# A change to a kernel

A Trainium2 kernel in raw Bass. Each change is traced through the code before it is run; then its result is given, and at the end why.

## The inputs

From the reference program:

~~~python
kernel_name = 'mk_gnn_resnorm_d4_gnn_r16_47c2c6'
~~~

The reference program's inputs, by name, type and shape:

~~~text
x: float32 [12500, 128]
src: int32 [200000]
dst: int32 [200000]
edge_type_8: int32 [200000]
edge_weight: float32 [200000]
L0_gnn_W1: float32 [128, 256]
L0_gnn_W2: float32 [256, 128]
L1_gnn_weight: float32 [4, 128, 128]
L1_gnn_w_comp: float32 [8, 4]
L1_gnn_root_weight: float32 [128, 128]
L1_gnn_bias: float32 [128]
L2_gnn_W: float32 [128, 128]
L2_gnn_b: float32 [128]
L3_gnn_W: float32 [128, 128]
L3_gnn_att_src: float32 [8, 16]
L3_gnn_att_dst: float32 [8, 16]
L3_gnn_bias: float32 [128]
~~~

## The kernel

This version passes the check below. Parts that the changes do not touch are left out, as marked.

~~~python
import numpy as np
from contextlib import ExitStack
import concourse.bass as bass
from concourse import mybir
F32 = mybir.dt.float32
I32 = mybir.dt.int32
ALU = mybir.AluOpType
ACT = mybir.ActivationFunctionType
AX = mybir.AxisListType
P = 128
N = 12500
E = 200000
D = 128
HID = 256
RELS, BASES = 8, 4
HEADS, CH = 8, 16
K = 8
GE = K * P
NG = -(-E // GE)
RING = 4
# ... lines 21 to 23 left out
EC = EB * P
# ... lines 25 to 27 left out
WIN = P
TILES = -(-N // P)
BT = 7
BW = BT * P
NB = TILES // BT
assert NB * BT == TILES and NB % 2 == 0
TAIL = N - (TILES - 1) * P
NPAD = (TILES + 1) * P
ROW5 = D + HEADS
COPIES = 4
assert K % COPIES == 0
PER_COPY = K // COPIES
TRASH = TILES * P
BIG = 1.0e30
# ... lines 42 to 48 stand in the diff
    sems = {}
    with ctx:
        def sb(name, shape, dt=F32):
            return ctx.enter_context(nc.sbuf_tensor(name, shape, dt))
        def sem(name):
            if name not in sems:
                sems[name] = ctx.enter_context(nc.semaphore(name))
            return sems[name]
        gcn_table = nc.dram_tensor("gcn_table", (NPAD, D), F32, kind="Internal").ap()
        rel_table = nc.dram_tensor("rel_table", (TILES * P * RELS, D), F32, kind="Internal").ap()
        hyp_table = nc.dram_tensor("hyp_table", (TILES * P, D), F32, kind="Internal").ap()
        att_table = nc.dram_tensor("att_table", (TILES * P, ROW5), F32, kind="Internal").ap()
        rows0 = nc.dram_tensor("rows0", (NPAD, D), F32, kind="Internal").ap()
        src_pad = nc.dram_tensor("src_pad", (NG * GE,), I32, kind="Internal").ap()
# ... lines 63 to 66 left out
        rows2 = nc.dram_tensor("rows2", (TILES * P, D), F32, kind="Internal").ap()
        rows3 = nc.dram_tensor("rows3", (TILES * P, D), F32, kind="Internal").ap()
        acc = sb("acc", [P, NPAD])
        state = sb("state", [P, NPAD])
        ring = sb("ring", [P, RING, K, ROW5])
        idx = sb("idx", [P, RING, K], I32)
        sel = sb("sel", [P, 2, K, WIN])
        srcT = sb("srcT", [P, EC])
        relT = sb("relT", [P, EC])
        dstT = sb("dstT", [P, EC])
        wT = sb("wT", [P, EC])
        startT = sb("startT", [P, EC])
        lastT = sb("lastT", [P, EC])
        dstrel = sb("dstrel", [P, EC])
# ... lines 81 to 87 stand in the diff
        ones = sb("ones", [P, P])
        first = sb("first", [P, P])
        lower = sb("lower", [P, P])
        node_of = sb("node_of", [P, NG])
# ... lines 92 to 97 left out
        rounds = sb("rounds", [1, 2], I32)
# ... lines 99 to 120 left out
        sq = sb("sq", [P, BW])
# ... lines 122 to 126 left out
        psum = ctx.enter_context(nc.psum_tensor("psum", [P, 8, 512], F32))
        def pblk(u):
            return psum[:, 2 * u:2 * u + 2, :].rearrange("p b c -> p (b c)")[:, 0:BW]
# ... lines 130 to 133 left out
        class Chain:
            def __init__(self, eng, name):
                self.eng, self.sem, self.n = eng, sem(name), 0
                self.off = 0
            def __call__(self, ins):
                ins.then_inc(self.sem, 1)
                self.n += 1
                self.eng.wait_ge(self.sem, self.off + self.n)
            def loop(self, it, per):
                self.off, self.per, self.n = it * per, per, 0
            def end(self):
                assert self.n == self.per, (self.n, self.per)
        for name in ("load", "copied", "made", "fin", "dve", "pe", "act", "pool", "issued",
                     "slot", "staged", "g0", "g1", "g2", "g3", "selected", "added",
                     "h1", "h1r", "proj", "projused", "tstored0", "tstored1",
                     "xin0", "xin1", "summed", "rowsT", "var", "sdev", "normed", "stored0",
# ... lines 150 to 156 stand in the diff
        def raw(i):
            return state[:, i * EC:(i + 1) * EC]
        def raw3(i):
            return raw(i).rearrange("r (b p) -> r b p", p=P)
        RS, RT, RD, RW, R5, R6, R7 = range(7)
        LISTS = ((RS, srcT), (R5, relT), (RD, dstT), (RW, wT), (R6, startT), (R7, lastT))
        QUARTERS = -(-EB // 4)
        with nc.Block() as block:
            @block.sync
            def _(sp):
                sp.wait_ge(sem("made"), 4)
                for i, a in ((RS, src), (RT, edge_type_8), (RD, dst), (RW, edge_weight)):
                    to = raw3(i) if i == RW else raw3(i).bitcast(I32)
# ... lines 170 to 213 left out
            def _(dve):
                made = sem("made")
                nc.vector.memset(raw3(RS).bitcast(I32)[:, EB - 1, :], 0)
                nc.vector.memset(raw3(RT).bitcast(I32)[:, EB - 1, :], 0).then_inc(made, 1)
                nc.vector.memset(raw3(RD).bitcast(I32)[:, EB - 1, :], N).then_inc(made, 1)
# ... lines 219 to 221 left out
                nc.vector.memset(acc[:, :], 0.0).then_inc(sem("act"), 1)
# ... lines 223 to 241 left out
                nc.vector.memset(sq[:, 0:1], 0.0).then_inc(sem("fin"), 1)
# ... lines 243 to 263 left out
                nc.vector.memset(sq[:, 1:2], 0.0).then_inc(sem("fin"), 1)
# ... lines 265 to 281 left out
                nc.vector.tensor_copy(WattT[:, :], psum[:, 4, 0:P]).then_inc(sem("act"), 1)
# ... lines 283 to 285 left out
            def _(pe):
# ... lines 287 to 305 left out
                nc.tensor.matmul(psum[:, 3, 0:1], ones[:, :], small[:, 0:1],
                                 start=True, stop=True).then_inc(sem("pe"), 1)
                nc.tensor.transpose(psum[:, 4, 0:P], Watt[:, 0:D], ident[:, :]).then_inc(sem("pe"), 1)
                pe.wait_ge(sem("act"), 2)
                nc.tensor.matmul(psum[:, 5, 0:2 * HEADS], WattT[:, :], attbd[:, :],
                                 start=True, stop=True).then_inc(sem("pe"), 1)
        fence()
        def round_setup(step, positions):
            with nc.Block() as block:
                @block.vector
                def _(dve):
                    c = Chain(dve, "dve")
# ... lines 318 to 324 stand in the diff
                    c(nc.vector.tensor_tensor(r3, g3, base[:, :].unsqueeze(2).to_broadcast([P, NG, K]),
                                              ALU.subtract))
                    c(nc.vector.memset(dstrel[:, CHUNKS:EC], -1.0))
                    if positions:
                        c(nc.vector.tensor_scalar(active[:, 0:1], iota_col[:, :], qround[:, :],
                                                  fast[:, :], ALU.is_equal, ALU.max))
                        c(nc.vector.tensor_scalar(active[:, 1:2], active[:, 0:1], 1.0, None,
                                                  ALU.subtract))
                        c(nc.vector.tensor_scalar(dstrel[:, :], dstrel[:, :], active[:, 0:1],
                                                  active[:, 1:2], ALU.mult, ALU.add))
                        c(nc.vector.tensor_scalar(qround[:, :], qround[:, :], 1.0, None, ALU.add))
                    if step:
                        c(nc.vector.tensor_scalar(wround[:, :], wround[:, :], float(step), None, ALU.add))
# ... lines 338 to 351 left out
        def gather_engines(block, table, list_T, width, more=0):
            def stage_index(n, u, act):
                act.wait_ge(sem("slot"), n + 1)
                nc.scalar.activation(idx[:, u, :], list_T[:, bass.ds(n * K, K)], ACT.Copy
                                     ).then_inc(sem("staged"), 1)
            @block.gpsimd
            def _(pool):
                def gather(n, u):
                    pool.wait_ge(sem("staged"), n + 1)
                    pool.sem_inc(sem("issued"), 1)
                    for k in range(K):
                        pool.indirect_dma_start(
                            out=ring[:, u, k, 0:width], out_offset=None, in_=table,
                            in_offset=bass.IndirectOffsetOnAxis(ap=idx[:, u, k:k + 1], axis=0)
                        ).then_inc(sem(f"g{u}"), 16)
                with pool.Fori(0, NG // RING) as it:
                    for u in range(RING):
                        gather(it * RING + u, u)
                for u in range(more):
                    gather(NG + u, u)
                for u in range(RING):
                    pool.wait_ge(sem(f"g{u}"), (NG // RING + (u < more)) * 16 * K)
                pool.dma_reset(range(sem("g0").num, sem("g3").num + 1))
            return stage_index
        def gather_pass(table, list_T, weights):
            with nc.Block() as block:
                stage_index = gather_engines(block, table, list_T, D)
# ... lines 379 to 384 left out
                def _(dve):
                    def select(n, v):
                        dve.wait_ge(sem("slot"), n + 3)
                        for k in range(K):
                            t = dstrel[:, bass.ds(n * K + k, 1)]
                            if weights is None:
                                ins = nc.vector.tensor_scalar(sel[:, v, k, :], iota_row[:, :], t, None,
                                                              ALU.is_equal)
                            else:
                                ins = nc.vector.tensor_scalar(sel[:, v, k, :], iota_row[:, :], t,
                                                              weights[:, bass.ds(n * K + k, 1)],
                                                              ALU.is_equal, ALU.mult)
                        ins.then_inc(sem("selected"), 1)
                    nc.vector.memset(sq[:, 0:1], 0.0).then_inc(sem("added"), 2)
                    select(0, 0)
                    with dve.Fori(0, NG // RING) as it:
                        for u in range(RING):
# ... lines 402 to 404 left out
                            dve.wait_ge(sem("slot"), n + RING + 1)
# ... lines 406 to 410 left out
                def _(pe):
                    pe.sem_inc(sem("slot"), RING)
                    with pe.Fori(0, NG // RING) as it:
                        for u in range(RING):
                            n = it * RING + u
                            pe.wait_ge(sem(f"g{u}"), it * (16 * K) + 16 * K)
                            pe.wait_ge(sem("selected"), n + 1)
# ... lines 418 to 422 left out
                            last.then_inc(sem("slot"), 1)
# ... lines 424 to 435 left out
        def pad_inputs():
            with nc.Block() as block:
                pad = NG * GE - E
                @block.vector
                def _(dve):
                    nc.vector.memset(tout[0:1, 0, 0:pad].bitcast(I32), 0).then_inc(sem("dve"), 1)
                    nc.vector.memset(tout[0:1, 1, 0:pad].bitcast(I32), N).then_inc(sem("dve"), 1)
                @block.sync
                def _(sp):
                    load = sem("load")
                    sp.dma_start(rows0[0:N, :], x).then_inc(load, 16)
                    sp.dma_start(rows0[N:NPAD - P, :], acc[0:NPAD - P - N, 0:D]).then_inc(load, 16)
                    for table in (rows0, gcn_table):
                        sp.dma_start(table[NPAD - P:NPAD, :], acc[:, 0:D]).then_inc(load, 16)
# ... lines 450 to 453 left out
                    for to, i in ((src_pad, 0), (dst_pad, 1)):
                        sp.dma_start(to[E:NG * GE].rearrange("(a n) -> a n", a=1),
                                     tout[0:1, i, 0:pad].bitcast(I32)).then_inc(load, 16)
# ... lines 457 to 469 left out
        def scatter_pass(table, parts):
            with nc.Block() as block:
# ... lines 472 to 484 left out
                def _(dve):
                    dve.sem_inc(sem("selected"), 1)
                    c = Chain(dve, "dve")
                    with dve.Fori(0, NG // 2) as it:
                        c.loop(it, 12)
                        for v in range(2):
                            n = it * 2 + v
                            cols = bass.ds(n * K, K)
# ... lines 493 to 497 left out
                            dve.wait_ge(sem("selected"), n + 1)
# ... lines 499 to 512 left out
                            nc.vector.tensor_tensor(sel[:, v, :, :], equal,
                                                    wT[:, cols].unsqueeze(2).to_broadcast([P, K, P]),
                                                    ALU.mult).then_inc(sem("selected"), 1)
                        c.end()
                @block.tensor
                def _(pe):
                    pe.sem_inc(sem("scaled"), 2)
                    with pe.Fori(0, NG // 2) as it:
                        for v in range(2):
                            n = it * 2 + v
                            pe.wait_ge(sem("selT"), n + 1)
                            pe.wait_ge(sem("msg"), n + 1)
# ... lines 525 to 529 left out
                            pe.wait_ge(sem("selected"), n + 2)
                            pe.wait_ge(sem("msg"), n + 2)
# ... lines 532 to 538 left out
                def _(act):
                    act.sem_inc(sem("msg"), 1)
                    act.sem_inc(sem("staged"), 1)
                    with act.Fori(0, NG // RING) as it:
                        for u in range(RING):
# ... lines 544 to 546 left out
                            nc.scalar.activation(msgs, psum[:, 0:2, :].rearrange("p b c -> p (b c)"),
                                                 ACT.Copy).then_inc(sem("msg"), 1)
                            act.wait_ge(sem("scaled"), n + 3)
                            act.wait_ge(sem("slot"), n + 1)
                            nc.scalar.activation(idx[:, u, :], sidxT[:, bass.ds(n * K, K)], ACT.Copy)
                            nc.scalar.activation(ring[:, u, :, 0:D],
                                                 psum[:, 2:4, :].rearrange("p b (k f) -> p (b k) f", f=D),
                                                 ACT.Copy).then_inc(sem("staged"), 1)
                @block.gpsimd
                def _(pool):
# ... lines 557 to 567 left out
                    pool.sem_inc(sem("slot"), RING - 1)
                    with pool.Fori(0, NG // RING) as it:
                        for u in range(RING):
                            n = it * RING + u
                            pool.wait_ge(sem("staged"), n + 2)
                            pool.sem_inc(sem("issued"), 1)
                            for k in range(K):
# ... lines 575 to 577 left out
                                pool.sem_inc(sem("slot" if k == K - 1 else "issued"), 1)
                                scatter(k % COPIES, ring[:, u, k, 0:D], idx[:, u, k:k + 1])
                    for r in range(COPIES):
                        pool.wait_ge(sem(f"g{r}"), (NG * PER_COPY + 1) * 16)
# ... lines 582 to 588 left out
        def sum_copies(parts, transposed):
            slot = state[:, 0:2 * COPIES * BW].rearrange("p (a r w) -> p a r w", a=2, r=COPIES)
# ... lines 591 to 642 left out
        def gcn_dense():
            with nc.Block() as block:
# ... lines 645 to 674 left out
                def _(dve):
                    dve.sem_inc(sem("projused"), 1)
                    with dve.Fori(0, NB // 2) as it:
                        for u in range(2):
# ... lines 679 to 681 left out
                            nc.vector.tensor_copy(xT[:, u, :], pblk(2)).then_inc(sem("projused"), 1)
# ... lines 683 to 695 left out
        def residual_norm(kind, res, store):
            with nc.Block() as block:
# ... lines 698 to 724 left out
                def _(act):
                    with act.Fori(0, NB // 2) as it:
                        for u in range(2):
                            b = it * 2 + u
                            if kind not in ("gcn", "hyp"):
                                act.wait_ge(sem("rowsT"), b + 1)
                                cols = bass.ds(b * BW, BW)
# ... lines 732 to 766 left out
                def _(dve):
                    per = {"gcn": 1, "rel": 1, "hyp": 1, "att": 4}[kind] + 3
                    dve.sem_inc(sem("summed"), 2)
                    c = Chain(dve, "dve")
                    with dve.Fori(0, NB // 2) as it:
                        c.loop(it, 2 * per)
                        for u in range(2):
# ... lines 774 to 812 left out
                            dve.sem_inc(sem("issued"), 1)
# ... lines 814 to 816 left out
                            dve.sem_inc(sem("issued"), 1)
# ... lines 818 to 830 left out
        def project(kind):
            with nc.Block() as block:
                @block.scalar
                def _(act):
                    with act.Fori(0, NB // 2) as it:
                        for u in range(2):
                            b = it * 2 + u
                            cols = bass.ds(b * BW, BW)
                            act.wait_ge(sem("rowsT"), b + 1)
                            nc.scalar.activation(stage[:, u, :], acc[:, cols], ACT.Copy
                                                 ).then_inc(sem("staged"), 1)
                            if kind == "rel":
                                act.wait_ge(sem("xTready"), b + 1)
                                nc.scalar.activation(state[:, cols], xT[:, u, :], ACT.Copy
                                                     ).then_inc(sem("saved"), 1)
                                for t in range(BT):
                                    n = it * (2 * BT) + (u * BT + t)
                                    act.wait_ge(sem("proj"), n + 1)
                                    act.wait_ge(sem(f"tstored{(u * BT + t) % 2}"),
                                                it * (16 * BT) + ((u * BT + t) // 2 * 16 + 16))
                                    nc.scalar.activation(tout[:, (u * BT + t) % 2, 0:512],
                                                         psum[:, 4 + 2 * ((u * BT + t) % 2), :], ACT.Copy
# ... lines 853 to 859 stand in the diff
                    pe.sem_inc(sem("rowsT"), 2)
                    with pe.Fori(0, NB // 2) as it:
                        for u in range(2):
                            b = it * 2 + u
# ... lines 864 to 866 left out
                            for t in range(BT):
                                last = nc.tensor.transpose(pblk(0)[:, t * P:(t + 1) * P],
                                                           stage[:, u, t * P:(t + 1) * P], ident[:, :])
# ... lines 870 to 903 left out
                def _(dve):
# ... lines 905 to 911 left out
                    with dve.Fori(0, NB // 2) as it:
                        for u in range(2):
# ... lines 914 to 917 left out
                            nc.vector.tensor_copy(xT[:, u, :], pblk(0)).then_inc(sem("xTready"), 1)
                            dve.sem_inc(sem("issued"), 1)
# ... lines 920 to 1005 left out
        def row_factor(kind):
            with nc.Block() as block:
                @block.vector
                def _(dve):
# ... lines 1010 to 1022 left out
                    if kind == "log":
# ... lines 1024 to 1042 left out
                        c(nc.vector.tensor_tensor(f, f, y, ALU.add))
                    else:
# ... lines 1045 to 1048 left out
                        c(nc.vector.tensor_tensor(f, y, z, ALU.mult))
# ... lines 1050 to 1052 left out
                    nc.scalar.activation(rown[:, 0, :], rown[:, 0, :], ACT.Sqrt).then_inc(sem("sdev"), 1)
                    act.wait_ge(sem("var"), 2)
                    nc.scalar.activation(rown[:, 2, :], rown[:, 2, :], ACT.Ln if kind == "log" else ACT.Tanh
                                         ).then_inc(sem("sdev"), 1)
# ... lines 1057 to 1077 stand in the diff
            bT = psum[0:64, T_BANK, P:2 * P]
# ... lines 1079 to 1105 stand in the diff
                    def sel_out(n):
                        act.wait_ge(sem("selT"), n + 1)
# ... lines 1108 to 1135 stand in the diff
                        dve.wait_ge(sem("slot"), n + (RING - 1))
                        nc.vector.tensor_tensor(
                            sel[:, v, :, :], iota_row[:, :].unsqueeze(1).to_broadcast([P, K, WIN]),
                            dstrel[:, bass.ds(n * K, K)].unsqueeze(2).to_broadcast([P, K, WIN]),
                            ALU.is_equal).then_inc(sem("selected"), 1)
                    def stage_logits(n, u, count):
                        dve.wait_ge(sem(f"g{u}"), count)
                        dve.wait_ge(sem("vT"), n + 1)
                        nc.vector.tensor_copy(heads(logits), ring[:, u, :, D:ROW5])
                        nc.vector.tensor_copy(
                            heads(starts), startT[:, bass.ds(n * K, K)].unsqueeze(2).to_broadcast(
                                [P, K, HEADS])).then_inc(sem("vstage"), 1)
                    def scan(n):
                        dve.wait_ge(sem("bstage"), n + 1)
                        nc.vector.tensor_tensor_scan(runmax, starts_T, sT, -BIG, ALU.add, ALU.max
                                                     ).then_inc(sem("runmax"), 1)
                    def take_last(n, c):
                        dve.wait_ge(sem("runT"), n + 1)
                        last = lastT[:, bass.ds(n * K, K)]
                        nc.vector.tensor_tensor(runlast[:, :, 0:HEADS], heads(rB),
                                                last.unsqueeze(2).to_broadcast([P, K, HEADS]), ALU.mult)
                        nc.vector.tensor_copy(runlast[:, :, HEADS:HEADS + 1], last.unsqueeze(2)
                                              ).then_inc(sem("runlast"), 1)
                    def group_max(n, c):
                        dve.wait_ge(sem("nodemax"), n + 1)
                        c(nc.vector.tensor_scalar(absent, nM[:, :, HEADS], 1.0, BIG,
                                                  ALU.subtract, ALU.mult))
                        c(nc.vector.tensor_tensor(cand, nM[:, :, 0:HEADS],
# ... lines 1164 to 1286 stand in the diff
                @block.vector
                def _(dve):
                    c = Chain(dve, "dve")
                    for step in steps:
                        c(step())
            fence()
        def attention():
            start_rounds(positions=True)
            with nc.Fori(0, rounds_w()):
                small_steps(lambda: nc.vector.memset(qround[:, :], 0.0))
                with nc.Fori(0, nc.values_load(rounds[0:1, 1:2], min_val=1, max_val=P)):
# ... lines 1298 to 1312 left out
        if layers > 2:
            row_factor("log")
            project("hyp")
            segment_sum(hyp_table, srcT, wT)
            relu_rows()
            row_factor("exp")
            residual_norm("hyp", rows2, rows3 if layers > 3 else out)
        if layers > 3:
            small_steps(lambda: nc.vector.memset(state[0:STW, :], 0.0),
                        lambda: nc.vector.memset(state[ME:ME + HEADS, :], -BIG))
            project("att")
            attention()
            residual_norm("att", rows3, out)
LAYERS = 4
NAMES = ("x", "src", "dst", "edge_type_8", "edge_weight", "L0_gnn_W1", "L0_gnn_W2", "L1_gnn_weight",
         "L1_gnn_w_comp", "L1_gnn_root_weight", "L1_gnn_bias", "L2_gnn_W", "L2_gnn_b", "L3_gnn_W",
         "L3_gnn_att_src", "L3_gnn_att_dst", "L3_gnn_bias")
def kernel(**inputs):
# ... lines 1331 to 1334 left out
    for name in NAMES:
        a = np.ascontiguousarray(inputs[name])
        arrays["in_" + name] = a
        args.append(nc.dram_tensor("in_" + name, a.shape, mybir.dt.from_np(a.dtype),
# ... lines 1339 to 1342 left out
~~~

## The check

Each version is built for the chip and then run in the instruction-level simulator with its race detector on. The run must end, and the outputs must be finite and agree with the reference within bounds. A version can fail by a data race, a semaphore race, a deadlock, NaN or inf, wrong values, a read of memory that it has not written, or a refusal by the build. The simulator fills memory that was never written with NaN and refuses most reads of bytes that still belong to an earlier tile.

## Change 1, to the kernel above

~~~diff
--- before.py
+++ after.py
@@ -42,7 +42,9 @@
 EPS = 1e-5
 NEG = 0.2
 CLIP = float(np.float32(1.0 - 1e-7))
-AD, ME, DEN, STW = 0, 32, 64, 72
+ME, DEN, STW = 0, 8, 16
+AD = 32
+AHEAD = 2
 def gnn_kernel(nc, x, src, dst, edge_type_8, edge_weight, W1, W2, Vb, w_comp, root, bias1,
                W_hyp, b_hyp, W_att, att_src, att_dst, bias3, out, layers=4):
     ctx = ExitStack()
@@ -81,7 +83,7 @@
         sidxT = dstrel
         dbase = sb("dbase", [P, NG])
         base = sb("base", [P, NG])
-        base_i = sb("base_i", [1, NG], I32)
+        base_i = sb("base_i", [1, NG + AHEAD], I32)
         iota_row = sb("iota_row", [P, WIN])
         iota_col = sb("iota_col", [P, 1])
         ident = sb("ident", [P, P])
@@ -150,7 +152,7 @@
                      "xTready", "xTfree", "saved", "tA", "tB",
                      "winread", "winT", "targets", "fac", "rowcopy", "selT", "selTc", "atedge", "logit",
                      "ex", "msg", "summedE", "newrow", "newT", "wback",
-                     "vstage", "vT", "bstage", "runmax", "runT", "runlast", "nodemax", "mg"):
+                     "below", "vstage", "vT", "bstage", "runmax", "runT", "runlast", "nodemax", "mg"):
             sem(name)
         def edges(ap, row0, n):
             return ap[row0 * P:(row0 + n) * P]
@@ -318,7 +320,8 @@
                     c(nc.vector.tensor_scalar(small[:, 1:2], wround[:, :], slow[:, :], None, ALU.mult))
                     c(nc.vector.tensor_scalar(base[:, :], dbase[:, :], fast[:, :], small[:, 1:2],
                                               ALU.mult, ALU.add))
-                    c(nc.vector.tensor_copy(base_i[:, :], base[0:1, :]))
+                    c(nc.vector.tensor_copy(base_i[:, 0:NG], base[0:1, :]))
+                    c(nc.vector.memset(base_i[:, NG:NG + AHEAD], 0))
                     c(nc.vector.tensor_scalar(node_of[:, :], base[:, :], iota_col[:, :], None, ALU.add))
                     g3 = dstT[:, 0:CHUNKS].rearrange("p (g k) -> p g k", k=K)
                     r3 = dstrel[:, 0:CHUNKS].rearrange("p (g k) -> p g k", k=K)
@@ -853,7 +856,7 @@
                                                          ).then_inc(sem("tA"), 1)
                             if kind == "att":
                                 act.wait_ge(sem("proj"), b + 1)
-                                nc.scalar.activation(state[0:HEADS, cols], pblk(1)[0:HEADS, :], ACT.Copy
+                                nc.scalar.activation(state[AD:AD + HEADS, cols], pblk(1)[0:HEADS, :], ACT.Copy
                                                      ).then_inc(sem("saved"), 1)
                 @block.tensor
                 def _(pe):
@@ -1057,21 +1060,31 @@
             fence()
         flat = tout[:, :, :].rearrange("p a w -> p (a w)")
         sel_edge = flat[:, 0:GE].rearrange("p (k e) -> p k e", e=P)
-        logits = flat[:, GE:GE + K * HEADS]
-        starts = flat[:, GE + 64:GE + 128]
-        starts_T = flat[0:64, GE + 128:GE + 256]
-        runmax = flat[0:64, GE + 256:GE + 384]
-        runlast = flat[:, GE + 384:GE + 384 + K * 9].rearrange("p (k c) -> p k c", c=9)
-        cand = flat[:, GE + 456:GE + 520].rearrange("p (k h) -> p k h", h=HEADS)
-        absent = flat[:, GE + 520:GE + 528]
-        groupmax = flat[:, GE + 528:GE + 536]
-        scale = flat[:, GE + 536:GE + 544]
-        elog = flat[:, GE + 544:GE + 608]
-        elog2 = flat[:, GE + 608:GE + 672]
-        new_state = flat[:, GE + 672:GE + 672 + STW]
-        state_win = flat[0:STW, GE + 744:GE + 872]
+        spot = [GE]
+        def buf(width, parts=P):
+            spot[0] += width
+            assert spot[0] <= 2 * RELS * D
+            return flat[0:parts, spot[0] - width:spot[0]]
+        logits = buf(K * HEADS)
+        starts = buf(K * HEADS)
+        starts_T = buf(P, K * HEADS)
+        runmax = buf(P, K * HEADS)
+        runlast = buf(K * 9).rearrange("p (k c) -> p k c", c=9)
+        cand = buf(K * HEADS).rearrange("p (k h) -> p k h", h=HEADS)
+        absent = buf(K)
+        groupmax = buf(HEADS)
+        target = buf(4 * HEADS).rearrange("p (v c) -> p v c", v=2)
+        below = buf(2 * HEADS)
+        scale = buf(2 * HEADS)
+        elog = buf(K * HEADS)
+        elog2 = buf(K * HEADS)
+        new_state = buf(STW)
+        add_den = buf(HEADS)
+        state_win = buf(P, STW)
+        ad_win = buf(P, HEADS)
         acc_win = sq[:, 0:WIN]
         new_rows = sq[:, WIN:WIN + D]
+        add_rows = sq[:, 2 * WIN:2 * WIN + D]
         def attention_pass():
             T_BANK, N_BANK, S_BANK, A_BANK, X_BANK, O_BANK, Y_BANK = 0, 1, 2, 4, 5, 6, 7
             sT = psum[0:64, T_BANK, 0:P]
@@ -1079,27 +1092,27 @@
             rB = psum[:, T_BANK, 2 * P:2 * P + 64]
             nM = psum[:, N_BANK, 0:K * 9].rearrange("p (k c) -> p k c", c=9)
             sE = psum[:, S_BANK:S_BANK + 2, :].rearrange("p b c -> p (b c)")
-            wS = psum[:, A_BANK, 0:STW]
-            aE = psum[:, A_BANK, P:2 * P].rearrange("p (k c) -> p k c", c=16)
+            aE = psum[:, A_BANK, 0:P].rearrange("p (k c) -> p k c", c=2 * HEADS)
             xW = psum[:, X_BANK, 0:D]
+            wS = psum[:, X_BANK, D:D + STW]
+            wA = psum[:, X_BANK, 2 * D:2 * D + HEADS]
             oW = psum[:, O_BANK, 0:ROW5]
             yW = psum[:, Y_BANK, 0:P]
             yS = psum[0:STW, Y_BANK, P:2 * P]
             def heads(ap):
                 return ap.rearrange("p (k h) -> p k h", h=HEADS)
             with nc.Block() as block:
-                stage_index = gather_engines(block, att_table, srcT, ROW5, 1)
+                stage_index = gather_engines(block, att_table, srcT, ROW5, AHEAD)
                 @block.scalar
                 def _(act):
-                    def windows(n):
-                        b = act.value_load(base_i[0:1, bass.ds(n, 1)], min_val=0, max_val=N)
-                        act.wait_ge(sem("wback"), n + 1)
-                        act.wait_ge(sem("atedge"), n + 1)
-                        act.sem_inc(sem("issued"), 1)
+                    def base_of(n):
+                        return act.value_load(base_i[0:1, bass.ds(n, 1)], min_val=0, max_val=N)
+                    def logit_window(b):
+                        nc.scalar.activation(ad_win, state[AD:AD + HEADS, bass.ds(b, WIN)], ACT.Copy
+                                             ).then_inc(sem("winread"), 1)
+                    def sum_windows(b):
                         nc.scalar.activation(state_win, state[0:STW, bass.ds(b, WIN)], ACT.Copy)
-                        nc.scalar.activation(acc_win, acc[:, bass.ds(b, WIN)], ACT.Copy
-                                             ).then_inc(sem("winread"), 1)
-                        return b
+                        nc.scalar.activation(acc_win, acc[:, bass.ds(b, WIN)], ACT.Copy)
                     def starts_out(n):
                         act.wait_ge(sem("vT"), n + 2)
                         nc.scalar.activation(starts_T, bT, ACT.Copy).then_inc(sem("bstage"), 1)
@@ -1108,28 +1121,43 @@
                         act.wait_ge(sem("atedge"), n + 1)
                         nc.scalar.activation(sel_edge.rearrange("p k e -> p (k e)"), sE, ACT.Copy
                                              ).then_inc(sem("selTc"), 1)
-                    act.sem_inc(sem("wback"), 1)
-                    for u in range(RING - 1):
+                    def weights_of_edges(n, u):
+                        act.wait_ge(sem("logit"), n + 1)
+                        nc.scalar.activation(ring[:, u, :, D:ROW5], heads(elog), ACT.Exp
+                                             ).then_inc(sem("ex"), 1)
+                    for u in range(RING):
                         stage_index(u, u, act)
+                    logit_window(base_of(0))
                     starts_out(0)
                     sel_out(0)
+                    starts_out(1)
+                    act.wait_ge(sem("winT"), 1)
+                    act.sem_inc(sem("issued"), 1)
+                    sum_windows(base_of(0))
+                    logit_window(base_of(1))
+                    weights_of_edges(0, 0)
+                    sel_out(1)
                     with act.Fori(0, NG // RING) as it:
+                        at = [base_of(it * RING), base_of(it * RING + 1)]
                         for u in range(RING):
                             n = it * RING + u
-                            b = windows(n)
-                            act.wait_ge(sem("targets"), n + 1)
-                            nc.scalar.activation(scale, groupmax, ACT.Exp).then_inc(sem("fac"), 1)
-                            stage_index(n + (RING - 1), (u + RING - 1) % RING, act)
-                            starts_out(n + 1)
-                            act.wait_ge(sem("logit"), n + 1)
-                            nc.scalar.activation(ring[:, u, :, D:ROW5], heads(elog), ACT.Exp
-                                                 ).then_inc(sem("ex"), 1)
-                            sel_out(n + 1)
-                            act.wait_ge(sem("newT"), n + 2)
+                            at.append(base_of(n + 2))
+                            act.wait_ge(sem("below"), n + 1)
+                            nc.scalar.activation(scale, below, ACT.Exp).then_inc(sem("fac"), 1)
+                            stage_index(n + RING, u, act)
+                            starts_out(n + 2)
+                            weights_of_edges(n + 1, (u + 1) % RING)
+                            act.wait_ge(sem("newT"), n + 1)
                             act.sem_inc(sem("issued"), 1)
-                            nc.scalar.activation(acc[:, bass.ds(b, WIN)], yW, ACT.Copy)
-                            nc.scalar.activation(state[0:STW, bass.ds(b, WIN)], yS, ACT.Copy
+                            nc.scalar.activation(acc[:, bass.ds(at[u], WIN)], yW, ACT.Copy)
+                            nc.scalar.activation(state[0:STW, bass.ds(at[u], WIN)], yS, ACT.Copy
                                                  ).then_inc(sem("wback"), 1)
+                            act.wait_ge(sem("wback"), n + 1)
+                            act.wait_ge(sem("winT"), n + 2)
+                            act.sem_inc(sem("issued"), 1)
+                            sum_windows(at[u + 1])
+                            logit_window(at[u + 2])
+                            sel_out(n + 2)
                 @block.vector
                 def _(dve):
                     def select(n, v):
@@ -1164,123 +1192,168 @@
                                                   absent.unsqueeze(2).to_broadcast([P, K, HEADS]), ALU.add))
                         c(nc.vector.tensor_reduce(groupmax, cand.rearrange("p k h -> p h k"),
                                                   axis=AX.X, op=ALU.max))
+                    def node_values(n, v, c):
+                        dve.wait_ge(sem("winT"), n + 1)
+                        nc.vector.tensor_copy(target[:, v, 0:HEADS], wA)
+                        c(nc.vector.tensor_tensor(groupmax, groupmax, wA, ALU.add))
+                        nc.vector.scalar_tensor_tensor(out=target[:, v, HEADS:2 * HEADS], in0=groupmax,
+                                                       scalar=NEG, in1=groupmax, op0=ALU.mult,
+                                                       op1=ALU.max).then_inc(sem("targets"), 1)
+                    def edge_logits(n, u, c):
+                        dve.wait_ge(sem("atedge"), n + 2)
+                        c(nc.vector.tensor_tensor(heads(elog), ring[:, u, :, D:ROW5],
+                                                  aE[:, :, 0:HEADS], ALU.add))
+                        c(nc.vector.scalar_tensor_tensor(out=elog2, in0=elog, scalar=NEG, in1=elog,
+                                                         op0=ALU.mult, op1=ALU.max))
+                        c(nc.vector.tensor_tensor(heads(elog), heads(elog2), aE[:, :, HEADS:2 * HEADS],
+                                                  ALU.subtract))
+                        nc.vector.tensor_scalar(elog, elog, 0.0, None, ALU.min
+                                                ).then_inc(sem("logit"), 1)
+                    def messages(n, u):
+                        dve.wait_ge(sem("ex"), n + 1)
+                        nc.vector.tensor_tensor(
+                            ring[:, u, :, 0:D].rearrange("p k (h c) -> p k h c", c=CH),
+                            ring[:, u, :, 0:D].rearrange("p k (h c) -> p k h c", c=CH),
+                            ring[:, u, :, D:ROW5].unsqueeze(3).to_broadcast([P, K, HEADS, CH]),
+                            ALU.mult).then_inc(sem("msg"), 1)
                     c = Chain(dve, "dve")
-                    c(nc.vector.memset(new_state, 0.0))
-                    nc.vector.memset(elog2, 0.0).then_inc(sem("vT"), 1)
+                    dve.sem_inc(sem("vT"), 1)
                     select(0, 0)
                     stage_logits(0, 0, 16 * K)
                     scan(0)
                     take_last(0, c)
                     group_max(0, c)
-                    first_part = c.n
+                    node_values(0, 0, c)
+                    select(1, 1)
+                    stage_logits(1, 1, 16 * K)
+                    edge_logits(0, 0, c)
+                    scan(1)
+                    messages(0, 0)
+                    take_last(1, c)
+                    group_max(1, c)
+                    before = c.n
                     with dve.Fori(0, NG // RING) as it:
-                        per = 13
-                        c.off, c.per, c.n = it * (RING * per) + first_part, RING * per, 0
+                        per = 9
+                        c.off, c.per, c.n = it * (RING * per) + before, RING * per, 0
                         for u in range(RING):
                             n = it * RING + u
-                            w = (u + 1) % RING
-                            dve.wait_ge(sem("winT"), n + 1)
-                            dve.wait_ge(sem("atedge"), n + 1)
-                            dve.wait_ge(sem("newT"), n + 1)
-                            c(nc.vector.tensor_copy(new_state[:, AD:AD + HEADS], wS[:, AD:AD + HEADS]))
-                            c(nc.vector.tensor_tensor(groupmax, groupmax, new_state[:, AD:AD + HEADS],
-                                                      ALU.add))
-                            c(nc.vector.scalar_tensor_tensor(out=groupmax, in0=groupmax, scalar=NEG,
-                                                             in1=groupmax, op0=ALU.mult, op1=ALU.max))
-                            c(nc.vector.tensor_tensor(new_state[:, ME:ME + HEADS], groupmax,
-                                                      wS[:, ME:ME + HEADS], ALU.max))
-                            nc.vector.tensor_tensor(groupmax, wS[:, ME:ME + HEADS],
+                            v = u % 2
+                            node_values(n + 1, 1 - v, c)
+                            group = target[:, v, HEADS:2 * HEADS]
+                            c(nc.vector.tensor_tensor(new_state[:, ME:ME + HEADS], wS[:, ME:ME + HEADS],
+                                                      group, ALU.max))
+                            nc.vector.tensor_tensor(below[:, 0:HEADS], wS[:, ME:ME + HEADS],
+                                                    new_state[:, ME:ME + HEADS], ALU.subtract)
+                            nc.vector.tensor_tensor(below[:, HEADS:2 * HEADS], group,
                                                     new_state[:, ME:ME + HEADS], ALU.subtract
-                                                    ).then_inc(sem("targets"), 1)
-                            select(n + 1, (u + 1) % 2)
-                            stage_logits(n + 1, w, it * (16 * K) + (16 * K if u < RING - 1 else 32 * K))
-                            dve.wait_ge(sem("atedge"), n + 2)
-                            c(nc.vector.tensor_tensor(heads(elog), ring[:, u, :, D:ROW5],
-                                                      aE[:, :, 0:HEADS], ALU.add))
-                            c(nc.vector.scalar_tensor_tensor(out=elog2, in0=elog, scalar=NEG, in1=elog,
-                                                             op0=ALU.mult, op1=ALU.max))
-                            c(nc.vector.tensor_tensor(heads(elog), heads(elog2), aE[:, :, HEADS:16],
-                                                      ALU.subtract))
-                            nc.vector.tensor_scalar(elog, elog, 0.0, None, ALU.min
-                                                    ).then_inc(sem("logit"), 1)
-                            scan(n + 1)
-                            dve.wait_ge(sem("ex"), n + 1)
-                            nc.vector.tensor_tensor(
-                                ring[:, u, :, 0:D].rearrange("p k (h c) -> p k h c", c=CH),
-                                ring[:, u, :, 0:D].rearrange("p k (h c) -> p k h c", c=CH),
-                                ring[:, u, :, D:ROW5].unsqueeze(3).to_broadcast([P, K, HEADS, CH]),
-                                ALU.mult).then_inc(sem("msg"), 1)
-                            take_last(n + 1, c)
+                                                    ).then_inc(sem("below"), 1)
+                            select(n + 2, v)
+                            stage_logits(n + 2, (u + 2) % RING,
+                                         it * (16 * K) + (16 * K if u < RING - 2 else 32 * K))
                             dve.wait_ge(sem("slot"), n + (RING + 1))
                             dve.wait_ge(sem("fac"), n + 1)
-                            c(nc.vector.tensor_tensor(
+                            nc.vector.tensor_tensor(
                                 new_rows.rearrange("p (h c) -> p h c", c=CH),
                                 xW.rearrange("p (h c) -> p h c", c=CH),
-                                scale.unsqueeze(2).to_broadcast([P, HEADS, CH]), ALU.mult))
-                            c(nc.vector.tensor_tensor(new_rows, new_rows, oW[:, 0:D], ALU.add))
-                            c(nc.vector.tensor_tensor(new_state[:, DEN:DEN + HEADS],
-                                                      wS[:, DEN:DEN + HEADS], scale, ALU.mult))
+                                scale[:, 0:HEADS].unsqueeze(2).to_broadcast([P, HEADS, CH]), ALU.mult)
+                            nc.vector.tensor_tensor(
+                                add_rows.rearrange("p (h c) -> p h c", c=CH),
+                                oW[:, 0:D].rearrange("p (h c) -> p h c", c=CH),
+                                scale[:, HEADS:2 * HEADS].unsqueeze(2).to_broadcast([P, HEADS, CH]),
+                                ALU.mult)
                             nc.vector.tensor_tensor(new_state[:, DEN:DEN + HEADS],
-                                                    new_state[:, DEN:DEN + HEADS], oW[:, D:ROW5], ALU.add
+                                                    wS[:, DEN:DEN + HEADS], scale[:, 0:HEADS], ALU.mult)
+                            c(nc.vector.tensor_tensor(add_den, oW[:, D:ROW5], scale[:, HEADS:2 * HEADS],
+                                                      ALU.mult))
+                            nc.vector.tensor_tensor(new_rows, new_rows, add_rows, ALU.add)
+                            nc.vector.tensor_tensor(new_state[:, DEN:DEN + HEADS],
+                                                    new_state[:, DEN:DEN + HEADS], add_den, ALU.add
                                                     ).then_inc(sem("newrow"), 1)
-                            group_max(n + 1, c)
+                            edge_logits(n + 1, (u + 1) % RING, c)
+                            scan(n + 2)
+                            messages(n + 1, (u + 1) % RING)
+                            take_last(n + 2, c)
+                            group_max(n + 2, c)
                         c.end()
                 @block.tensor
                 def _(pe):
-                    def front1(n, v):
-                        pe.wait_ge(sem("selected"), n + 1)
+                    def turn_logits(n):
                         pe.wait_ge(sem("vstage"), n + 1)
                         pe.sem_inc(sem("issued"), 1)
                         nc.tensor.transpose(sT, logits, ident[:, :])
                         nc.tensor.transpose(bT, starts, ident[:, :]).then_inc(sem("vT"), 1)
+                    def turn_selection(n, v):
+                        pe.wait_ge(sem("selected"), n + 1)
                         pe.wait_ge(sem("selTc"), n + 1)
                         for k in range(K):
                             last = nc.tensor.transpose(sE[:, k * P:(k + 1) * P], sel[:, v, k, :],
                                                        ident[:, :])
                         last.then_inc(sem("selT"), 1)
-                    def front2(n):
+                    def turn_maxima(n):
                         pe.wait_ge(sem("runmax"), n + 1)
                         pe.sem_inc(sem("issued"), 1)
                         nc.tensor.transpose(rB, runmax, ident[0:64, 0:64]).then_inc(sem("runT"), 1)
-                    def front3(n, v):
+                    def maxima_to_nodes(n, v):
                         pe.wait_ge(sem("runlast"), n + 1)
                         for k in range(K):
                             last = nc.tensor.matmul(nM[:, k, :], sel[:, v, k, :], runlast[:, k, :],
                                                     start=True, stop=True)
                         last.then_inc(sem("nodemax"), 1)
+                    def values_to_edges(n, v):
+                        pe.wait_ge(sem("targets"), n + 1)
+                        pe.wait_ge(sem("selTc"), n + 2)
+                        for k in range(K):
+                            last = nc.tensor.matmul(aE[:, k, :], sel_edge[:, k, :], target[:, v, :],
+                                                    start=True, stop=True)
+                        last.then_inc(sem("atedge"), 1)
+                    def group_sums(n, u, v):
+                        pe.wait_ge(sem("msg"), n + 1)
+                        for k in range(K):
+                            last = nc.tensor.matmul(oW, sel[:, v, k, :], ring[:, u, k, :],
+                                                    start=(k == 0), stop=(k == K - 1))
+                        last.then_inc(sem("slot"), 1)
+                    def turn_windows(sums):
+                        if sums:
+                            nc.tensor.transpose(xW, acc_win, ident[:, :])
+                            nc.tensor.transpose(wS, state_win, ident[0:STW, 0:STW])
+                        nc.tensor.transpose(wA, ad_win, ident[0:HEADS, 0:HEADS]).then_inc(sem("winT"), 1)
                     pe.sem_inc(sem("slot"), RING)
-                    pe.sem_inc(sem("newT"), 1)
                     pe.sem_inc(sem("atedge"), 1)
                     pe.sem_inc(sem("selTc"), 1)
-                    front1(0, 0)
-                    front2(0)
-                    front3(0, 0)
+                    pe.wait_ge(sem("winread"), 1)
+                    pe.sem_inc(sem("issued"), 1)
+                    turn_windows(False)
+                    turn_logits(0)
+                    turn_maxima(0)
+                    turn_selection(0, 0)
+                    maxima_to_nodes(0, 0)
+                    values_to_edges(0, 0)
+                    turn_logits(1)
+                    pe.wait_ge(sem("targets"), 1)
+                    turn_maxima(1)
+                    turn_selection(1, 1)
+                    pe.wait_ge(sem("winread"), 2)
+                    pe.sem_inc(sem("issued"), 1)
+                    turn_windows(True)
+                    maxima_to_nodes(1, 1)
+                    group_sums(0, 0, 0)
                     with pe.Fori(0, NG // RING) as it:
                         for u in range(RING):
                             n = it * RING + u
                             v = u % 2
-                            pe.wait_ge(sem("winread"), n + 1)
-                            nc.tensor.transpose(wS, state_win, ident[0:STW, 0:STW])
-                            nc.tensor.transpose(xW, acc_win, ident[:, :]).then_inc(sem("winT"), 1)
-                            pe.wait_ge(sem("targets"), n + 1)
-                            pe.wait_ge(sem("selTc"), n + 2)
-                            for k in range(K):
-                                last = nc.tensor.matmul(
-                                    aE[:, k, :], sel_edge[:, k, :],
-                                    new_state[:, 0:64].rearrange("p (a b) -> p a b", b=32)[:, :, 0:HEADS],
-                                    start=True, stop=True)
-                            last.then_inc(sem("atedge"), 1)
-                            front1(n + 1, (u + 1) % 2)
-                            front2(n + 1)
-                            pe.wait_ge(sem("msg"), n + 1)
-                            for k in range(K):
-                                last = nc.tensor.matmul(oW, sel[:, v, k, :], ring[:, u, k, :],
-                                                        start=(k == 0), stop=(k == K - 1))
-                            last.then_inc(sem("slot"), 1)
-                            front3(n + 1, (u + 1) % 2)
+                            values_to_edges(n + 1, 1 - v)
+                            turn_logits(n + 2)
                             pe.wait_ge(sem("newrow"), n + 1)
                             nc.tensor.transpose(yW, new_rows, ident[:, :])
+                            pe.sem_inc(sem("issued"), 1)
                             nc.tensor.transpose(yS, new_state, ident[:, :]).then_inc(sem("newT"), 1)
+                            turn_maxima(n + 2)
+                            turn_selection(n + 2, v)
+                            pe.wait_ge(sem("winread"), n + 3)
+                            pe.sem_inc(sem("issued"), 1)
+                            turn_windows(True)
+                            maxima_to_nodes(n + 2, v)
+                            group_sums(n + 1, (u + 1) % RING, 1 - v)
             fence()
         def small_steps(*steps):
             with nc.Block() as block:
~~~

### Trace

1. Hunks in order.
 - Constants: `ME, DEN, STW = 0, 8, 16`, `AD = 32`, `AHEAD = 2`.
 - `base_i` becomes [1, NG+2], with its tail set to 0 in `round_setup`. A semaphore `below` is added.
 - `project("att")` writes `state[AD:AD + HEADS, cols]`.
 - The scratch views of `tout` are rebuilt by `buf`; `target`, `below`, `add_den`, `ad_win` and `add_rows` are new.
 - PSUM: `wS` and a new `wA` move to bank 5 beside `xW`; `aE` keeps bank 4.
 - ACT, DVE and PE are re-pipelined so that group n+1's logits and group n+2's front end overlap group n's update.

2. Space in `tout` (2*RELS*D = 2048 columns). From 1024: logits 1088, starts 1152, starts_T 1280, runmax 1408, runlast 1480, cand 1544, absent 1552, groupmax 1560, target 1592, below 1608, scale 1624, elog 1688, elog2 1752, new_state 1768, add_den 1776, state_win 1904, ad_win 2032. The assert holds. `add_rows` ends at column 384 of 896 in `sq`.

3. Counts. NG = ceil(200000/1024) = 196, divisible by RING. `stage_index(n + RING, ...)` stages 200 groups while the gathers use 198, so surplus `staged` does no harm. The last staging waits for `slot` >= 200; PE gives 4 + 1 + 195 = 200 before trip 195's own group_sums, so it is met. `base_of(n + 2)` reaches 197, inside 198. `at[u + 2]` at u=3 is index 5 of a list of 6.

4. Chain count: node_values 1, the new maximum 1, add_den 1, edge_logits 3, group_max 3 make 9, equal to `per = 9`.

5. Does the prologue deadlock?
 - ACT copies window 0 (`winread` 1); PE turns it (`winT` 1), then turns logits 0 (`vT` 2), and ACT's `starts_out(0)` passes.
 - DVE scans, takes maxima and raises `targets` 1. PE's values_to_edges(0) needs `selTc` 2, raised by `sel_out(0)`.
 - `starts_out(1)` needs `vT` 3, from `turn_logits(1)`, which needs `vstage` 2; DVE gives that before edge_logits(0).
 - `weights_of_edges(0, 0)` needs `logit` 1, then DVE passes `ex` 1. group_sums(0) brings `slot` to 5. No circle.

6. First trip, n=0. DVE has `winT` 2, raises `targets` 2 and `below` 1, selects group 2 at `slot` 5, and stages logits 2 at `vT` 3. With `fac` 1 it raises `newrow` 1. PE's values_to_edges(1) needs `selTc` 3, given by the prologue's `sel_out(1)`. ACT needs `logit` 2, which follows `newrow`, then `newT` 1. PE waits for `winread` 3, which ACT raises after `wback` 1. Every wait has an earlier producer; trip n shifts each value by n.

7. Bank 5: can PE rewrite `wS`, `xW` or `wA` under DVE? `pe.wait_ge(sem("winread"), n + 3)` follows ACT's `newT` wait, hence `newrow` n+1, whose instruction follows all DVE reads of that bank. ACT and DVE are strict FIFO by the Trainium skill's PSUM page. Ordered.

8. Other banks.
 - Bank 0: `turn_logits(n + 2)` waits for `vstage` n+3, after DVE's take_last(n+1); scan waits for `bstage`, so ACT's read of `bT` is over.
 - Bank 4: `targets` n+2 follows edge_logits(n).
 - Bank 6: `msg` n+2 follows the reads of `oW`.
 - Bank 7: the next `newrow` sits behind `winT`, which sits behind `wback`.

9. SBUF reuse. `sel[:, v]` is refilled at `slot` n+5, after group_sums(n). `target[:, 1 - v]` is refilled after edge_logits waited for the older `atedge`. `ad_win`, `acc_win` and `state_win` are refilled after `winT` n+2. `acc` is read for the next window only after `act.wait_ge(sem("wback"), n + 1)`; the dropped initial increment matches that count. All closed.

10. Arithmetic. Each group uses its own maximum, and `below` rescales both the old sums and the new ones. An absent node gives about -2e29, which is finite; its exponentials are 0 or 1 against a zero sum. No DVE instruction takes two PSUM tensors.

11. Who writes every byte that `logit_window` reads? `state[AD:AD + HEADS, bass.ds(b, WIN)]` covers partitions 32 to 39. `project` fills `cols`, in all NB*BW = TILES*P = 98*128 = 12544 columns. `state` is NPAD = 12672 wide. The unchanged step `nc.vector.memset(state[0:STW, :], 0.0)` used to cover partitions 0 to 71, and so the old AD rows 0 to 7 past column 12544. With STW = 16 it covers partitions 0 to 15 only.

12. Are the columns past 12544 reached? The load bound is `max_val=N` = 12500, so a window may end at 12628, which is why `acc` and `state` carry an extra tile. The last group starts at edge 199680 and holds 320 real edges. With destinations in order, about 16 edges a node, its base is near node 12480 and its window ends near 12608. How `dbase` and `fast` are formed is left out; if the slow path were taken with a base stepping by 128, the last window would end at 12544 exactly. The run-based scan and the per-position slow rounds suggest that the drawn case is the fast one.

13. Could another line have written `state[32:40, 12544:]`? The `raw` slices end at 7*EC. Lines 21 to 23 hide EB, but 1568 chunks suggest EB = 13 and an end of 11648. `sum_copies` ends at 7168; the "rel" save uses the same `cols`. No printed line reaches there; a left-out one might. If none does, the bytes are NaN: `wA` takes them, `target` too, and the matmul into `aE` multiplies them by zeros and spoils the whole group.

14. DEN = 8 is also read in `residual_norm`, whose lines are left out; a direct operand at partition 8 cannot be judged. Nothing printed decides it.

15. Weighing. The schedule holds in waits, banks and counts. The moved AD rows lost the clearing of their pad columns, and the last window very probably crosses 12544. That read comes at `logit_window` for group 195, before any output of this layer. The forecast is a read of memory never written, which might also be reported as NaN; a left-out memset or a different base would let it pass.

Verdict before the run: it reads memory that it has not written, or goes out of bounds (chance of passing: 32 in 100).

### Result

The version read memory that it had not written, or went out of bounds.

~~~text
RuntimeError: Attempt to read data for sbuf tensor state (id: 7) accessed memory that's partially uninitialized
~~~

## Trying a fix

Steps 11 to 13 likely found it: the partly uninitialized `state` fits partitions 32 to 39, columns 12544 to 12671, read by `logit_window`; with `STW = 16` the memset stops at partition 15. A repair can clear the moved rows before `project("att")` fills its 12544 columns.

~~~diff
--- before.py
+++ after.py
@@ -1392,5 +1392,5 @@
             residual_norm("hyp", rows2, rows3 if layers > 3 else out)
         if layers > 3:
-            small_steps(lambda: nc.vector.memset(state[0:STW, :], 0.0),
+            small_steps(lambda: nc.vector.memset(state[0:AD + HEADS, :], 0.0),
                         lambda: nc.vector.memset(state[ME:ME + HEADS, :], -BIG))
             project("att")
~~~

The memset now covers partitions 0 to 39 over all 12672 columns, so a window past column 12544 reads zeros in the AD rows. It still precedes the -BIG memset of ME and, behind a fence, the projection. No semaphore count or space changes. What remains is a fault the stop hid, such as a race in the new schedule. The waits traced so far favour a pass. Chance of passing: 77 in 100.

The patched version passed the check.

The run confirms that clearing partitions 0 to 39 over the full width removes the refusal; it does not show which group first read the pad, and the patched version was not run on a chip. The patch cures the fault: the bytes become defined zeros before `project("att")`. It also clears partitions 16 to 31, which no printed line reads after that memset, and gives up no overlap and no part of the change.

## Why change 1 failed

The rule comes from the message: a read of `state` such as `logit_window`'s may not include unwritten bytes. Before the change the AD rows lay on partitions 0 to 7, inside `state[0:STW, :]` with `STW` = 72, so the memset covered their pad columns as well. The load allows a base up to `N` = 12500, and any window that starts above 12416 passes column 12544.

A chip does not refuse the read. No edge points at node 12544 or later, so those values meet zero selection weights; finite leftovers would vanish, NaN or infinity might not. What stale SBUF would hold is not settled, and it is not run.

The trace in hindsight. The forecast was right. Step 11 decided it, by comparing the 12544 columns written with the 12672 allocated and seeing the memset shrink to 16 partitions.

Step 12 rested on left-out lines (`dbase`, `fast`) and on an assumed destination order. The result and the one-line repair support a window past 12544, but group 195 as the first reader is not shown. Step 13 rested on `EB`, hidden, and on unseen writers; the result and the pass after the wider memset support that the pad had none. Its NaN path did not come first: the read itself was refused.

Step 14's doubt about `DEN` = 8 is settled for the build and the simulator only, since the patched version keeps that layout. The patch leaves the waits and banks of steps 5 to 9 unchanged, and the patched version passes.

To carry over. When rows of a state buffer move to other partitions, check that every byte of their new place that a read can reach is written before it, by a memset or by another writer, pad columns included, up to the end of the furthest dynamic window. A memset whose bounds use the changed constants may no longer cover them.
